# A change to a kernel

A Trainium2 kernel in raw Bass. Each change is traced through the code before it is run; then its result is given, and at the end why.

## The inputs

From the reference program:

~~~python
kernel_name = 'mk_adaln_d1_jaxref_r8_2db6c0'
_drawn_inputs = setup_inputs
def setup_inputs(seed: int=0):
    np.random.seed(seed)
    _w = jnp.asarray
    def _L0_attn_setup():
        import jax, jax.numpy as jnp
        import numpy as np
        BH = 32
        BW = 32
        key = jax.random.key(seed)
        k1, k2, k3, k4 = jax.random.split(key, 4)
        B, S, K, N = (2, 256, 512, 512)
        data = jax.random.normal(k1, (B, S, K), dtype=jnp.float32)
        weight = jax.random.normal(k2, (N, K), dtype=jnp.float32) * 0.02
        bias = jax.random.normal(k3, (N,), dtype=jnp.float32) * 0.02
        Nb, Kb = (N // BH, K // BW)
        block_on = jax.random.uniform(k4, (Nb, Kb)) < 0.3
        mask = jnp.repeat(jnp.repeat(block_on, BH, axis=0), BW, axis=1).astype(jnp.int32)
        return {'data': data, 'mask': mask, 'weight': weight, 'bias': bias}
    _L0_attn_in = _L0_attn_setup()
    def _L0_ffn_setup():
        import jax, jax.numpy as jnp
        import numpy as np
        DIM = 512
        HID = 1376
        R = 16
        SCALING = 32.0 / 16.0
        def _lora_linear(x, w, a, b):
            base = jnp.einsum('bsd,od->bso', x, w)
            low = jnp.einsum('bsr,or->bso', jnp.einsum('bsd,rd->bsr', x, a), b)
            return base + low * SCALING
        key = jax.random.key(seed)
        ks = jax.random.split(key, 10)
        s_in = 1.0 / np.sqrt(DIM)
        s_hid = 1.0 / np.sqrt(HID)
        return {'x': jax.random.normal(ks[0], (4, 256, DIM), jnp.float32), 'w1': jax.random.normal(ks[1], (HID, DIM), jnp.float32) * s_in, 'w3': jax.random.normal(ks[2], (HID, DIM), jnp.float32) * s_in, 'w2': jax.random.normal(ks[3], (DIM, HID), jnp.float32) * s_hid, 'lora_A1': jax.random.normal(ks[4], (R, DIM), jnp.float32) * s_in, 'lora_B1': jax.random.normal(ks[5], (HID, R), jnp.float32) * 0.02, 'lora_A3': jax.random.normal(ks[6], (R, DIM), jnp.float32) * s_in, 'lora_B3': jax.random.normal(ks[7], (HID, R), jnp.float32) * 0.02, 'lora_A2': jax.random.normal(ks[8], (R, HID), jnp.float32) * s_hid, 'lora_B2': jax.random.normal(ks[9], (DIM, R), jnp.float32) * 0.02}
    _L0_ffn_in = _L0_ffn_setup()
    _L0_c = _w((lambda *s: np.random.randn(*s).astype(np.float32) * 0.05)(2, 512))
    _L0_wmod = _w((lambda *s: np.random.randn(*s).astype(np.float32) * 0.05)(512, 6 * 512) * 512 ** (-0.5))
    _d = {'L0_attn_data': _L0_attn_in['data'], 'L0_attn_mask': _L0_attn_in['mask'], 'L0_attn_weight': _L0_attn_in['weight'], 'L0_attn_bias': _L0_attn_in['bias'], 'L0_ffn_w1': _L0_ffn_in['w1'], 'L0_ffn_w3': _L0_ffn_in['w3'], 'L0_ffn_w2': _L0_ffn_in['w2'], 'L0_ffn_lora_A1': _L0_ffn_in['lora_A1'], 'L0_ffn_lora_B1': _L0_ffn_in['lora_B1'], 'L0_ffn_lora_A3': _L0_ffn_in['lora_A3'], 'L0_ffn_lora_B3': _L0_ffn_in['lora_B3'], 'L0_ffn_lora_A2': _L0_ffn_in['lora_A2'], 'L0_ffn_lora_B2': _L0_ffn_in['lora_B2'], 'L0_c': _L0_c, 'L0_wmod': _L0_wmod}
    _x0 = _d['L0_attn_data']
    _d['L0_attn_data'] = jax.random.normal(jax.random.fold_in(jax.random.key(seed), 1), (2, 512, 512), dtype=_x0.dtype)
    del _x0
    return _d
def setup_inputs(seed=0):
    import zlib
    import numpy as np
    out = dict(_drawn_inputs(seed))
    spreads = {}
    factors = {'L0_attn_bias': 8.0}
    for name, (base, spread) in spreads.items():
        noise = np.random.default_rng([zlib.crc32(name.encode()), seed]).standard_normal(out[name].shape)
        drawn = base * np.exp(spread * noise) if base else spread * noise
        out[name] = jnp.asarray(drawn.astype(out[name].dtype))
    for name, factor in factors.items():
        out[name] = (out[name] * factor).astype(out[name].dtype)
    return out
~~~

## The kernel

This version passes the check below. Parts that the changes do not touch are left out, as marked.

~~~python
from contextlib import ExitStack
import numpy as np
import concourse.bass as bass
from concourse import mybir
P = 128
ALU = mybir.AluOpType
ACT = mybir.ActivationFunctionType
AX = mybir.AxisListType
F32 = mybir.dt.float32
F32R = mybir.dt.float32r
I32 = mybir.dt.int32
B, S, D, HID, R = 2, 512, 512, 1376, 16
# ... lines 13 to 16 left out
KT = D // P
T = S // P
TILES = B * T
NORMS = 2 * TILES
HT = -(-HID // P)
WIDTH = [min(P, HID - j * P) for j in range(HT)]
NB = D // BLOCK
HALF = D // 2
# ... lines 25 to 27 left out
QUAD = 32
SHIFT_A, SCALE_A, GATE_A, SHIFT_F, SCALE_F, GATE_F = range(6)
A2_COLS = -(-HT // 2) * P
# ... lines 31 to 38 left out
LORA_RAW = sum(hi - lo for lo, hi in LORA_CUTS[0:LORA_EARLY])
ROWS = 6
SELECT, UV_SELECT = 0, KT
KEEP_B = UV_SELECT + 2 * QUAD
KEEP_A, KEEP_UV, HALF_ON = KEEP_B + 1, KEEP_B + 2, KEEP_B + 3
CONST_COLS = HALF_ON + 2
# ... lines 45 to 50 stand in the diff
FIRST_MERGES = 2
# ... lines 52 to 61 stand in the diff
SIDE_JOBS = side_jobs()
SIDE = {job: n for n, job in enumerate(SIDE_JOBS)}
def build(nc, x, x_cols, mask, weight, bias, ffn, lora, c, wmod_ca, wmod_sa, wmod, identity, blocks, consts, out):
    x_rows = x.rearrange("(b p t) d -> b p t d", b=B, p=P)
    out_rows = out.rearrange("b (p t) d -> b p t d", p=P)
    wmod_rows = wmod.rearrange("(k p) n -> p k n", p=P)
    with ExitStack() as ctx:
        def sb(name, shape, dt=F32, at=ctx):
            return at.enter_context(nc.sbuf_tensor(name, shape, dt))
        def sem(name):
            return ctx.enter_context(nc.semaphore(name))
        xt = sb("xt", [P, B, T, D])
        ht_hi = [sb(f"ht_hi{b}", [P, KT, S], F32R) for b in range(B)]
        ht_lo = [sb(f"ht_lo{b}", [P, KT, S], F32R) for b in range(B)]
# ... lines 76 to 84 left out
        shift = sb("shift", [P, KT, B])
        one_plus = sb("one_plus", [P, KT, B])
        stats = sb("stats", [P, 2, 6])
        moments = sb("moments", [P, NORMS, 2])
# ... lines 89 to 91 left out
        def weight_tiles(js, at):
            for j in js:
                up_hi.append(sb(f"w13_hi{j}", [P, KT, 2, WIDTH[j]], F32R, at))
                up_lo.append(sb(f"w13_lo{j}", [P, KT, 2, WIDTH[j]], F32R, at))
                down_hi.append(sb(f"w2_hi{j}", [P, D], F32R, at))
                down_lo.append(sb(f"w2_lo{j}", [P, D], F32R, at))
        up_hi, up_lo, down_hi, down_lo = [], [], [], []
        weight_tiles(range(1), ctx)
        with ExitStack() as early:
# ... lines 101 to 121 left out
            hbuf = sb("hbuf", [P, 2, S], at=early)
# ... lines 123 to 125 left out
        weight_tiles(range(1, HT), ctx)
        bias_sb = gate_row
        mid = [wa[:, t] for t in range(T)] + [work[:, t] for t in range(T)]
        gate_row_a = [mask_sb[:, b].bitcast(F32) for b in range(B)]
        acc = [ctx.enter_context(nc.psum_tensor(f"acc{t}", [P, D], F32)) for t in range(T)]
        up_a = ctx.enter_context(nc.psum_tensor("up_a", [P, S], F32))
        up_b = ctx.enter_context(nc.psum_tensor("up_b", [P, S], F32))
# ... lines 133 to 174 left out
        sa_ready = sem("sa_ready")
# ... lines 176 to 179 left out
        uv_ready = sem("uv_ready")
# ... lines 181 to 184 left out
        norm_rows_ready = sem("norm_rows_ready")
# ... lines 186 to 192 left out
        gates_ready = sem("gates_ready")
        gate_spread = sem("gate_spread")
        gate_copied = sem("gate_copied")
        gate_row_loaded = [[sem(f"gate_row_loaded{n}_{b}") for b in range(B)] for n in range(2)]
        stats_ready = sem("stats_ready")
        moments_ready = sem("moments_ready")
        exponent_ready = sem("exponent_ready")
        variance_ready = sem("variance_ready")
# ... lines 201 to 207 stand in the diff
        attn_out = sem("attn_out")
        attn_gated = sem("attn_gated")
        x1_by_pool = sem("x1_by_pool")
        x1_by_dve = sem("x1_by_dve")
# ... lines 212 to 216 left out
        h1_out = sem("h1_out")
        silu_ready = sem("silu_ready")
        h3_out = sem("h3_out")
        g_ready = sem("g_ready")
# ... lines 221 to 233 left out
        def weight_parts(r):
            j, n = divmod(r, 3)
            if n < 2:
                half = slice(n * KT // 2, (n + 1) * KT // 2)
                src = raw[:, r % SLOTS, 0:KT * WIDTH[j]].rearrange("p (k m n) -> p k m n", k=KT // 2, m=2)
                return src, up_hi[j][:, half], up_lo[j][:, half]
            return raw[0:WIDTH[j], r % SLOTS], down_hi[j][0:WIDTH[j]], down_lo[j][0:WIDTH[j]]
        def lora_place(n):
            start = sum(hi - lo for lo, hi in LORA_CUTS[n // LORA_EARLY * LORA_EARLY:n])
            return lora_raw[:, start:start + LORA_CUTS[n][1] - LORA_CUTS[n][0]]
        def turn_bank(q):
# ... lines 245 to 250 stand in the diff
        def x2_done(n):
            by_pool = sum(m in X2_POOL for m in range(n + 1))
            return (x2_by_pool, by_pool) if n in X2_POOL else (x2_by_dve, n + 1 - by_pool)
        def gate_bank(n):
            return side[SIDE[("gate", 1)] % 2] if n else up_b
        def moments_bank(b):
            return side[SIDE[("moments", 1)] % 2] if b else up_b
        def load_gates(queue, n, b):
            dst = gate_row if n else gate_row_a[b]
            for q in range(KT):
                row = q * QUAD + b
                queue.dma_start(dst[:, q * P:(q + 1) * P],
# ... lines 263 to 266 left out
        def _(sp):
# ... lines 268 to 297 left out
            for r in range(3 * HT):
# ... lines 299 to 301 left out
                elif r == 4:
                    sp.wait_ge(gates_ready, 1)
# ... lines 304 to 311 left out
            for b in range(B):
                sp.wait_ge(*((down_gated, T) if b else (gates_ready, 2)))
# ... lines 314 to 319 left out
        def _(pool):
# ... lines 321 to 324 left out
            for n, power in enumerate((-0.5, 0.5)):
                nc.gpsimd.memset(exponent[:, n], power).then_inc(exponent_ready, 1)
            def root(n, count, deviation=False):
                pool.wait_ge(moments_ready, n + count)
                at = slice(n, n + count)
                nc.gpsimd.tensor_scalar(rstd[:, at], moments[:, at, 1], EPS, None, ALU.add
                                        ).then_inc(variance_ready, count)
                pool.wait_ge(variance_ready, n + count)
                if deviation:
                    nc.gpsimd.tensor_tensor(moments[:, at, 1], rstd[:, at], exponent[:, 1, 0:count], ALU.pow
# ... lines 335 to 338 left out
            def x_low(k):
                pool.wait_ge(x_high_ready[1], k + 1)
                nc.gpsimd.tensor_tensor(ht_lo[1][:, k], x_chunk(1, k), f32(ht_hi[1][:, k]), ALU.subtract
                                        ).then_inc(x_low_ready[1], 1)
            def low(t):
                pool.wait_ge(high_ready, KT + t + 1)
                src = work[:, t].rearrange("p (k s) -> p k s", k=KT)
                tile = (slice(None), slice(None), slice(t * P, (t + 1) * P))
                nc.gpsimd.tensor_tensor(ht_lo[1][tile], src, f32(ht_hi[1][tile]), ALU.subtract
                                        ).then_inc(low_by_pool, 1)
            def spread(j):
                w = WIDTH[j]
                pool.wait_ge(parts_ready, 1 if j < 2 else LORA_EARLY + 1)
                pool.wait_ge(half_on_ready, 1)
                if j:
                    pool.wait_ge(merge_out, 3 * (j - 1) + 2)
                for n in range(2):
                    nc.gpsimd.tensor_scalar(b13[:, n, 0:w],
                                            f32(parts[:, LORA_B13 + j * P:LORA_B13 + j * P + w]),
                                            half_on[:, n:n + 1], None, ALU.mult).then_inc(b13_ready, 1)
            def add_x1(i):
                pool.wait_ge(attn_gated, i + 1)
                t = ORDER[i]
                nc.gpsimd.tensor_tensor(xt[:, 0, t], mid[t], xt[:, 0, t], ALU.add).then_inc(x1_by_pool, 1)
            def add_x2(n):
                b, t = divmod(n, T)
                pool.wait_ge(down_gated, n + 1)
                nc.gpsimd.tensor_tensor(xt[:, b, t], work[:, t], xt[:, b, t], ALU.add).then_inc(x2_by_pool, 1)
# ... lines 367 to 369 left out
            for k in range(1, KT):
                x_low(k)
            for i in X1_POOL:
                add_x1(i)
# ... lines 374 to 381 stand in the diff
            root(3 * T, 2)
            spread(5)
            root(3 * T + 2, 2)
            spread(6)
            low(0)
            spread(7)
            low(1)
            spread(8)
            low(2)
            spread(9)
            low(3)
            spread(10)
# ... lines 394 to 397 left out
        def _(act):
# ... lines 399 to 408 left out
            def ca_evacuate(n):
# ... lines 410 to 413 left out
                nc.scalar.activation(mod_rows[0:rows, 0:P], up_b[0:rows, 0:P], ACT.Copy).then_inc(ca_rows_ready, 1)
            def sa_evacuate():
                act.wait_ge(sa_out, 1)
                act.wait_ge(ca_cols_out, 2)
                nc.scalar.activation(mod_rows[:, 0:P], up_b[:, 0:P], ACT.Copy).then_inc(sa_rows_ready, 1)
            def mod_evacuate():
                act.wait_ge(mod_out, 1)
                act.wait_ge(gates_ready, 1)
                nc.scalar.activation(mod_rows[:], up_b[:, 0:HALF], ACT.Copy).then_inc(mod_rows_ready, 1)
            def x_high(b, k):
                act.wait_ge(xc_loaded[b][k], 16)
                nc.scalar.activation(ht_hi[b][:, k], x_chunk(b, k), ACT.Copy).then_inc(x_high_ready[b], 1)
            def masked_weight_high(b, k):
                act.wait_ge(wa_masked, k + 1)
                act.wait_ge(ca_ready, 2 if k else 1)
                nc.scalar.activation(wa_hi[b][:, k], wa[:, k], ACT.Identity, scale=scale_col(b, k)
                                     ).then_inc(wa_high_ready[b], 1)
            def norm_rows_evacuate(b):
                act.wait_ge(norm_rows_out, b + 1)
                at = slice(b * QUAD, b * QUAD + ROWS)
                nc.scalar.activation(norm_rows[at], moments_bank(b)[at], ACT.Copy).then_inc(norm_rows_ready, 1)
            def uv_high():
                act.wait_ge(uv_selected, 1)
                nc.scalar.activation(uv_parts[:], up_a[0:2 * QUAD], ACT.Copy).then_inc(uv_high_ready, 1)
            def gate_abs(n):
                act.wait_ge(gate_out, n + 1)
                act.wait_ge(*((cols_out, 1) if n else (sa_cols_out, 1)))
                nc.scalar.activation(mod_rows[:, 0:P], gate_bank(n)[:, 0:P], ACT.Abs, scale=2.0
                                     ).then_inc(gate_abs_ready, 1)
            def high(q):
                act.wait_ge(turned, q + 1)
                act.wait_ge(cols_ready, 1)
                act.wait_ge(attn_out, T)
                nc.scalar.activation(ht_hi[0][:, q], turn_bank(q)[:], ACT.Identity, bias=shift[:, q, 0:1],
# ... lines 448 to 457 stand in the diff
                src = side[SIDE[("turn", t)] % 2]
                for k in range(KT):
# ... lines 460 to 467 stand in the diff
            def weight_high(r):
                act.wait_ge(merged, r + 1)
                src, dst, _ = weight_parts(r)
                nc.scalar.activation(dst, src, ACT.Copy).then_inc(w_high_ready, 1)
            def lora_high(n):
                lo, hi = LORA_CUTS[n]
                act.wait_ge(lora_loaded[n], 16)
                nc.scalar.activation(parts[:, lo:hi], lora_place(n), ACT.Copy).then_inc(parts_high_ready, 1)
# ... lines 476 to 488 left out
            masked_weight_high(1, 3)
            x_high(1, 0)
            sa_evacuate()
# ... lines 492 to 516 stand in the diff
            for s in range(B * HT):
                w = WIDTH[s % HT]
                more = s + 1 < HT
                act.wait_ge(h1_out, s + 1)
# ... lines 521 to 528 stand in the diff
                act.wait_ge(g_ready, s + 1)
                nc.scalar.activation(g_hi[s % 2][0:w], g[0:w], ACT.Copy).then_inc(g_high_ready, 1)
                if more:
# ... lines 532 to 537 stand in the diff
        def _(dve):
            nc.vector.memset(f32(g_hi[0][:]), 1.0).then_inc(warm_ready, 1)
            def moment(n, src):
                if n >= 2:
# ... lines 542 to 544 left out
                nc.vector.bn_aggr(moments[:, n], stats[:, n % 2]).then_inc(moments_ready, 1)
            def moment_a(b, t):
                dve.wait_ge(x_loaded[b][t], 16)
                moment(NORM_A[b] + t, xt[:, b, t])
            def norm(n, b, t):
                dve.wait_ge(rstd_ready, n + 1)
                nc.vector.tensor_scalar(work[:, t], xt[:, b, t], moments[:, n, 0:1], rstd[:, n:n + 1],
                                        ALU.subtract, ALU.mult).then_inc(normed, 1)
            def norm_parts(b):
                dve.wait_ge(deviation_ready, b + 1)
                at = slice(NORM_A[b], NORM_A[b] + T)
                dve.wait_ge(norm_cols_cleared, 1)
                cols = norm_cols[:, :, b * QUAD:b * QUAD + ROWS].rearrange("p t (v c) -> p t v c", v=2)
                nc.vector.tensor_copy(cols[:, :, :, 0:2], moments[:, at].unsqueeze(3).broadcast_to([P, T, 2, 2])
                                      ).then_inc(norm_high_ready, 1)
                dve.wait_ge(norm_high_ready, b + 1)
                nc.vector.tensor_tensor(cols[:, :, :, 2], moments[:, at], f32(cols[:, :, :, 0]), ALU.subtract
# ... lines 562 to 570 stand in the diff
                                        ).then_inc(x_low_ready[0], 1)
            def columns_ca(n):
                dve.wait_ge(uv_cols_cleared, 1)
                dve.wait_ge(ca_cols_out, n + 1)
                src = up_b[:, 2 * P:3 * P].rearrange("p (k r) -> p k r", k=KT)[:, 1:KT, 0:B] if n else up_b[:, P:P + B]
                scales = uv_cols[:, :, 0:2 * B].rearrange("p k (b v) -> p k b v", v=2)[:, :, :, 0]
                nc.vector.tensor_scalar(scales[:, 1:KT] if n else scales[:, 0], src, 1.0, None, ALU.add
                                        ).then_inc(ca_ready, 1)
            def columns_sa():
                dve.wait_ge(sa_cols_out, 1)
                shifts = uv_cols[:, :, 0:2 * B].rearrange("p k (b v) -> p k b v", v=2)[:, :, :, 1]
                nc.vector.tensor_copy(shifts, up_b[:, P:2 * P].rearrange("p (k r) -> p k r", k=KT)[:, :, 0:B]
                                      ).then_inc(sa_ready, 1)
            def columns_f():
                dve.wait_ge(cols_out, 1)
                src = up_b[:, 0:HALF].rearrange("p (c v h b) -> p v h c b", c=2, v=2, h=2)
                nc.vector.tensor_copy(shift[:].rearrange("p (h c) b -> p h c b", h=2), src[:, 0, :, :, 0:B])
                nc.vector.tensor_scalar(one_plus[:].rearrange("p (h c) b -> p h c b", h=2), src[:, 1, :, :, 0:B],
                                        1.0, None, ALU.add).then_inc(cols_ready, 1)
            def mask_sum(k):
                dve.wait_ge(mask_loaded[k], 16)
                nc.vector.tensor_reduce(mask_part[:, k * NB:(k + 1) * NB],
                                        mask_sb[:, k].rearrange("p (n c) -> p n c", c=BLOCK),
                                        AX.X, ALU.add).then_inc(mask_summed, 1)
            def mask_weight(k):
                blocks = slice(k * NB, (k + 1) * NB)
                dve.wait_ge(mask_out, k + 1)
                nc.vector.tensor_scalar(block_on[:, blocks], up_a[:, blocks], 0.0, None, ALU.is_gt
# ... lines 599 to 602 left out
                nc.vector.tensor_tensor(tile, tile, block_on[:, blocks].unsqueeze(2).broadcast_to([P, NB, BLOCK]),
                                        ALU.mult).then_inc(wa_masked, 1)
            def masked_weight_low(b, k):
                dve.wait_ge(wa_high_ready[b], k + 1)
                nc.vector.scalar_tensor_tensor(wa_lo[b][:, k], wa[:, k], scale_col(b, k), f32(wa_hi[b][:, k]),
                                               ALU.mult, ALU.subtract).then_inc(wa_low_ready[b], 1)
            def uv_sum():
                dve.wait_ge(uv_out, 1)
                dve.wait_ge(bias_loaded, 16 * B)
                nc.vector.tensor_tensor(uv_rows[:], up_a[:], bias_sb[:], ALU.add).then_inc(uv_rows_ready, 1)
            def uv_split():
                dve.wait_ge(uv_high_ready, 1)
                dve.wait_ge(const_loaded, 16)
                nc.vector.scalar_tensor_tensor(uv_parts[:], f32(uv_parts[:]), const[0:2 * QUAD, KEEP_UV:KEEP_UV + 1],
                                               up_a[0:2 * QUAD], ALU.mult, ALU.add).then_inc(uv_ready, 1)
            def gates_of(n):
                dst = (gates_a, gates_f)[n]
                dve.wait_ge(gate_abs_ready, n + 1)
                nc.vector.tensor_scalar(dst[:], gate_bank(n)[:, 0:P], 0.0, -0.5, ALU.is_ge, ALU.add
                                        ).then_inc(gate_sign_ready, 1)
                dve.wait_ge(gate_sign_ready, n + 1)
                nc.vector.scalar_tensor_tensor(dst[:], mod_rows[:, 0:P], 2 * GATE_MIN, dst[:], ALU.max, ALU.mult
                                               ).then_inc(gates_ready, 1)
            def lora_part(n):
                lo, hi = LORA_CUTS[n]
                keep = KEEP_A if n in LORA_A else KEEP_B
                dve.wait_ge(parts_high_ready, n + 1)
                nc.vector.scalar_tensor_tensor(parts[:, lo:hi], f32(parts[:, lo:hi]), const[:, keep:keep + 1],
                                               lora_place(n), ALU.mult, ALU.add).then_inc(parts_ready, 1)
            def attn_gate(b, i):
                t = ORDER[i]
                dve.wait_ge(attn_out, b * T + i + 1)
                dve.wait_ge(rstd_ready, NORM_A[b] + T)
                if b:
                    dve.wait_ge(gate_row_loaded[0][b], 16 * KT)
                    dve.wait_ge(turned, KT)
                else:
                    dve.wait_ge(gate_copied, 1)
                n = NORM_A[b] + t
                nc.vector.scalar_tensor_tensor(mid[b * T + t], attn[b][t][:], rstd[:, n:n + 1], gate_row_a[b],
                                               ALU.mult, ALU.mult).then_inc(attn_gated, 1)
            def add_x1(b, i):
                t = ORDER[i]
                dve.wait_ge(attn_gated, b * T + i + 1)
                nc.vector.tensor_tensor(xt[:, b, t], mid[b * T + t], xt[:, b, t], ALU.add).then_inc(x1_by_dve, 1)
            def merge(r):
                src, _, _ = weight_parts(r)
                rows = WIDTH[r // 3] if r % 3 == 2 else P
                cols = D if r % 3 == 2 else KT * WIDTH[r // 3]
# ... lines 652 to 654 left out
                nc.vector.scalar_tensor_tensor(w, merge_bank(r)[0:rows, 0:cols], SCALING, w,
                                               ALU.mult, ALU.add).then_inc(merged, 1)
            def weight_low(r):
                src, high, low_part = weight_parts(r)
                dve.wait_ge(w_high_ready, r + 1)
                nc.vector.tensor_tensor(low_part, src, f32(high), ALU.subtract).then_inc(w_ready, 1)
            def down_end(n):
                b, t = divmod(n, T)
# ... lines 663 to 666 left out
                nc.vector.tensor_tensor(work[:, t], acc[t][:], gate_row[:], ALU.mult).then_inc(down_gated, 1)
# ... lines 668 to 670 left out
                nc.vector.tensor_tensor(xt[:, b, t], work[:, t], xt[:, b, t], ALU.add).then_inc(x2_by_dve, 1)
# ... lines 672 to 690 left out
            for t in range(T):
                moment_a(0, t)
            masked_weight_low(1, 1)
            norm_parts(0)
# ... lines 695 to 711 stand in the diff
                if i == 1:
                    columns_f()
            merge(0)
            for i in range(2):
                norm(NORM_F[0] + i, 0, ORDER[i])
            merge(1)
            for i in range(2, T):
                norm(NORM_F[0] + i, 0, ORDER[i])
# ... lines 720 to 734 stand in the diff
                more = s + 1 < HT
                if s + 1 <= HT:
                    weight_low(3 * (s + 1) - 1)
                if more:
                    merge(3 * (s + 1))
                    merge(3 * (s + 1) + 1)
                    weight_low(3 * (s + 1))
# ... lines 742 to 747 stand in the diff
                if more:
                    merge(3 * (s + 1) + 2)
                dve.wait_ge(g_high_ready, s + 1)
# ... lines 751 to 758 stand in the diff
                    for i in range(T):
                        add_x1(1, i)
                elif s in (2, 3):
                    for t in (2 * s - 4, 2 * s - 3):
                        dve.wait_ge(x1_by_dve, T - len(X1_POOL) + ORDER.index(t) + 1)
# ... lines 764 to 767 left out
                if s == HT:
                    for n in range(T):
                        down_end(n)
            for n in range(T, TILES):
                down_end(n)
        @block.tensor
        def _(pe):
# ... lines 775 to 781 stand in the diff
                        pe.wait_ge(norm_rows_ready, 2)
# ... lines 783 to 789 stand in the diff
            def turn(q):
                pe.wait_ge(normed, T)
                if q == 0:
                    pe.wait_ge(merged, FIRST_MERGES)
                elif q == 2:
                    pe.wait_ge(attn_gated, T)
                dst = turn_bank(q)
                for t in range(T):
                    last = nc.tensor.transpose(dst[:, t * P:(t + 1) * P], work[:, t, q * P:(q + 1) * P], ident[:])
                last.then_inc(turned, 1)
            def turn_tile(t):
                dst = free_side(("turn", t))
                pe.wait_ge(normed, T + t + 1)
                for k in range(KT):
                    last = nc.tensor.transpose(dst[:, k * P:(k + 1) * P], work[:, t, k * P:(k + 1) * P], ident[:])
                last.then_inc(turned, 1)
            def rows_ca(n):
                pe.wait_ge(ca_loaded[n], 16)
                for k in range(KT):
                    for q in range(1, KT) if n else (0,):
                        last = nc.tensor.matmul(up_b[q * QUAD:(q + 1) * QUAD, 0:P], silu_c[:, k], ca_sb[:, q, k],
                                                start=(k == 0), stop=(k == KT - 1))
                last.then_inc(ca_out, 1)
            def columns_ca(n):
                pe.wait_ge(ca_rows_ready, n + 1)
                rows = P if n else QUAD
                nc.tensor.transpose(up_b[:, (n + 1) * P:(n + 1) * P + rows], mod_rows[0:rows, 0:P],
                                    ident[0:rows, 0:rows]).then_inc(ca_cols_out, 1)
            def rows_sa():
                pe.wait_ge(sa_loaded, 16)
                pe.wait_ge(ca_ready, 2)
                for k in range(KT):
                    for q in range(KT):
                        last = nc.tensor.matmul(up_b[q * QUAD:(q + 1) * QUAD, 0:P], silu_c[:, k],
                                                sa_sb[:, k, q * P:(q + 1) * P], start=(k == 0), stop=(k == KT - 1))
                last.then_inc(sa_out, 1)
            def columns_sa():
                pe.wait_ge(sa_rows_ready, 1)
                nc.tensor.transpose(up_b[:, P:2 * P], mod_rows[:, 0:P], ident[:]).then_inc(sa_cols_out, 1)
            def uv():
                pe.wait_ge(sa_ready, 1)
                pe.wait_ge(block_on_ready, KT)
                pe.wait_ge(wa_masked, KT)
                for k in range(KT):
                    last = nc.tensor.matmul(up_a[k * QUAD:(k + 1) * QUAD], uv_cols[:, k], wa[:, k],
                                            start=True, stop=True)
                last.then_inc(uv_out, 1)
            def uv_select():
                pe.wait_ge(uv_rows_ready, 1)
                pe.wait_ge(const_loaded, 16)
                nc.tensor.matmul(up_a[0:2 * QUAD], const[:, UV_SELECT:UV_SELECT + 2 * QUAD], uv_rows[:],
# ... lines 841 to 846 stand in the diff
                                               f32(norm_cols[:, t, 0:b * QUAD + ROWS]), ident[:])
# ... lines 848 to 854 stand in the diff
                        last = nc.tensor.matmul(up_b[q * QUAD:(q + 1) * QUAD, 0:HALF], silu_c[:, k],
                                                wmod_sb[:, k, at:at + HALF], start=(k == 0), stop=(k == KT - 1))
                last.then_inc(mod_out, 1)
            def columns_f():
                pe.wait_ge(mod_rows_ready, 1)
                for c in range(2):
                    last = nc.tensor.transpose(up_b[:, c * P:(c + 1) * P], mod_rows[:, c * P:(c + 1) * P], ident[:])
                last.then_inc(cols_out, 1)
            def gate_rows(n):
                at = ((GATE_F if n else GATE_A) - GATE_A) * D
                dst = free_side(("gate", 1)) if n else up_b
                if n:
# ... lines 867 to 873 stand in the diff
                                                wmod_sb[:, k, at + q * P:at + (q + 1) * P],
                                                start=(k == 0), stop=(k == KT - 1))
# ... lines 876 to 884 stand in the diff
            def mask_blocks(k):
                blocks = slice(k * NB, (k + 1) * NB)
                pe.wait_ge(mask_summed, k + 1)
                if k:
                    pe.wait_ge(block_on_ready, k)
                nc.tensor.matmul(up_a[:, blocks], block_ones[:], mask_part[:, blocks],
                                 start=True, stop=True).then_inc(mask_out, 1)
            def attend(b, k, m, tiles):
# ... lines 893 to 895 left out
                elif m == 1:
# ... lines 897 to 899 left out
                h, w = ((ht_hi, wa_hi), (ht_hi, wa_lo), (ht_lo, wa_hi))[m]
                for t in tiles:
                    if b and k == 0 and m == 0 and t in ORDER[0:2]:
                        pe.wait_ge(attn_gated, ORDER.index(t) + 1)
                    nc.tensor.matmul(attn[b][t][:], h[b][:, k, t * P:(t + 1) * P], w[b][:, k],
                                     start=(k == 0 and m == 0), stop=False)
            def attend_end(b):
                pe.wait_ge(norm_rows_ready, b + 1)
                pe.wait_ge(uv_ready, 1)
                rows = slice(b * QUAD, b * QUAD + ROWS)
                for t in ORDER:
                    nc.tensor.matmul(attn[b][t][:], norm_rows[rows, t * P:(t + 1) * P], uv_parts[rows],
                                     start=False, stop=True).then_inc(attn_out, 1)
            def merge(r):
                j, n = divmod(r, 3)
                w = WIDTH[j]
# ... lines 916 to 922 stand in the diff
                if n < 2:
                    pe.wait_ge(b13_ready, 2 * (j + 1))
                    for k in range(KT // 2):
                        at = LORA_A13 + (n * KT // 2 + k) * P
                        last = nc.tensor.matmul(dst[:, k * 2 * w:(k + 1) * 2 * w], parts[:, at:at + P],
                                                b13[:, :, 0:w], start=True, stop=True)
                else:
                    if j == 2:
                        pe.wait_ge(parts_ready, len(LORA_CUTS))
# ... lines 932 to 952 stand in the diff
                pe.wait_ge(g_low_ready, s + 1)
                pe.wait_ge(w_ready, 3 * j + 3)
                if j == 0:
# ... lines 956 to 959 left out
                last = nc.tensor.matmul(acc[t][:], lo, down_hi[j][0:w], start=False, stop=(j == HT - 1))
                if j == HT - 1:
                    last.then_inc(down_out, 1)
# ... lines 963 to 993 left out
            attend(1, 0, 1, first)
            columns_sa()
            attend(1, 1, 0, first)
# ... lines 997 to 1011 stand in the diff
            for m in range(3):
                attend(1, 0, m, last_two)
            mod_rows_f()
# ... lines 1015 to 1024 left out
            for q in range(KT):
                turn(q)
            for s in range(B * HT):
                more = s + 1 < HT
# ... lines 1029 to 1053 stand in the diff
                down(B * HT - 1, t)
def launch_inputs(x, mask, weight, bias, w1, w3, w2, a1, b1, a3, b3, a2, b2, c, wmod):
    def by_feature(m):
        return m.reshape(KT, P, -1).transpose(1, 0, 2)
    ffn = np.zeros((3 * HT, P, D), np.float32)
    for j, w in enumerate(WIDTH):
        both = np.stack([by_feature(up[j * P:j * P + w].T) for up in (w1, w3)], axis=2)
# ... lines 1061 to 1065 left out
    for n, (a, b) in enumerate(((a1, b1), (a3, b3))):
# ... lines 1067 to 1070 left out
    for j, w in enumerate(WIDTH):
# ... lines 1072 to 1120 left out
~~~

## The check

Each version is built for the chip and then run in the instruction-level simulator with its race detector on. The run must end, and the outputs must be finite and agree with the reference within bounds. A version can fail by a data race, a semaphore race, a deadlock, NaN or inf, wrong values, a read of memory that it has not written, or a refusal by the build. The simulator fills memory that was never written with NaN and refuses most reads of bytes that still belong to an earlier tile.

## Change 1, to the kernel above

~~~diff
--- before.py
+++ after.py
@@ -45,6 +45,7 @@
 ORDER = (2, 3, 0, 1)
 NORM_A, NORM_F = (0, 2 * T), (T, 3 * T)
 X1_POOL = (0, 1)
+WHOLE_DVE = (0, 1)
 X2_POOL = (0, 1, 2, T, T + 2)
 STEP_TURN = {4: 0, 5: 1, 6: 2, 7: 3}
 MERGES = [("merge", r) for r in range(3 * HT)]
@@ -52,10 +53,9 @@
 def side_jobs():
     jobs = [MERGES[2]]
     for s in range(HT):
+        jobs += MERGES[3 * (s + 1):3 * (s + 2)]
         if s == 0:
-            jobs += [("moments", 1)] + MERGES[3:5] + [("gate", 1), MERGES[5]]
-        else:
-            jobs += MERGES[3 * (s + 1):3 * (s + 2)]
+            jobs += [("gate", 1), ("moments", 1)]
         if s in STEP_TURN:
             jobs.append(("turn", STEP_TURN[s]))
     return jobs
@@ -201,7 +201,8 @@
         rstd_ready = sem("rstd_ready")
         normed = sem("normed")
         turned = sem("turned")
-        h_ready = sem("h_ready")
+        h_by_act = sem("h_by_act")
+        h_by_dve = sem("h_by_dve")
         high_ready = sem("high_ready")
         low_by_pool = sem("low_by_pool")
         low_by_dve = sem("low_by_dve")
@@ -245,6 +246,9 @@
             return (up_a, up_b, side[0], side[1])[q]
         def merge_bank(r):
             return (up_b, up_a)[r] if r < FIRST_MERGES else side[SIDE[("merge", r)] % 2]
+        def h_done(q):
+            by_dve = sum(n in WHOLE_DVE for n in range(q + 1))
+            return (h_by_dve, by_dve) if q in WHOLE_DVE else (h_by_act, q + 1 - by_dve)
         def x1_done(i):
             by_pool = sum(m in X1_POOL for m in range(i + 1))
             return (x1_by_pool, by_pool) if i in X1_POOL else (x1_by_dve, i + 1 - by_pool)
@@ -374,8 +378,8 @@
             spread(0)
             root(T, 2)
             root(T + 2, 2)
+            spread(1)
             root(2 * T, T, True)
-            spread(1)
             spread(2)
             spread(3)
             spread(4)
@@ -448,10 +452,9 @@
                                      scale=one_plus[:, q, 0:1]).then_inc(high_ready, 1)
             def whole(q):
                 act.wait_ge(high_ready, q + 1)
-                if q >= 2:
-                    act.wait_ge(low_by_dve, q - 1)
+                act.wait_ge(low_by_dve, q - 1)
                 nc.scalar.activation(hbuf[:, q % 2], turn_bank(q)[:], ACT.Identity, bias=shift[:, q, 0:1],
-                                     scale=one_plus[:, q, 0:1]).then_inc(h_ready, 1)
+                                     scale=one_plus[:, q, 0:1]).then_inc(h_by_act, 1)
             def modulate_tile(t):
                 act.wait_ge(turned, KT + t + 1)
                 act.wait_ge(cols_ready, 1)
@@ -460,8 +463,8 @@
                     last = nc.scalar.activation(
                         work[:, t, k * P:(k + 1) * P], src[:, k * P:(k + 1) * P], ACT.Identity,
                         bias=shift[:, k, 1:2], scale=one_plus[:, k, 1:2])
-                last.then_inc(h_ready, 1)
-                act.wait_ge(h_ready, KT + t + 1)
+                last.then_inc(h_by_act, 1)
+                act.wait_ge(*h_done(KT + t))
                 act.wait_ge(attn_out, TILES)
                 nc.scalar.activation(ht_hi[1][:, :, t * P:(t + 1) * P], work[:, t].rearrange("p (k s) -> p k s", k=KT),
                                      ACT.Copy).then_inc(high_ready, 1)
@@ -492,25 +495,22 @@
             x_high(1, 1)
             x_high(1, 2)
             x_high(1, 3)
+            gate_abs(0)
             norm_rows_evacuate(0)
-            gate_abs(0)
             uv_high()
+            act.wait_ge(gate_spread, 1)
+            nc.scalar.activation(gate_row_a[0], up_b[:], ACT.Copy).then_inc(gate_copied, 1)
             lora_high(0)
-            act.wait_ge(gate_spread, 1)
-            nc.scalar.activation(gate_row_a[0], up_a[:], ACT.Copy).then_inc(gate_copied, 1)
             lora_high(1)
             mod_evacuate()
             weight_high(0)
             lora_high(2)
             weight_high(1)
-            high(0)
-            high(1)
-            whole(0)
-            high(2)
-            high(3)
-            whole(1)
-            whole(2)
-            whole(3)
+            for q in range(KT):
+                high(q)
+            for q in range(KT):
+                if q not in WHOLE_DVE:
+                    whole(q)
             weight_high(2)
             for n in range(LORA_EARLY, len(LORA_CUTS)):
                 lora_high(n)
@@ -521,8 +521,6 @@
                 if s:
                     act.wait_ge(g_low_ready, s)
                 nc.scalar.activation(g[0:w], up_a[0:w], ACT.Silu).then_inc(silu_ready, 1)
-                if s == 0:
-                    norm_rows_evacuate(1)
                 if more:
                     weight_high(3 * (s + 1))
                     weight_high(3 * (s + 1) + 1)
@@ -532,6 +530,7 @@
                     weight_high(3 * (s + 1) + 2)
                 if s == 0:
                     gate_abs(1)
+                    norm_rows_evacuate(1)
                 if s in STEP_TURN:
                     modulate_tile(STEP_TURN[s])
         @block.vector
@@ -562,9 +561,13 @@
                                         ).then_inc(norm_cols_ready, 1)
             def low(q):
                 dve.wait_ge(high_ready, q + 1)
-                dve.wait_ge(h_ready, q + 1)
+                dve.wait_ge(*h_done(q))
                 nc.vector.tensor_tensor(ht_lo[0][:, q], hbuf[:, q % 2], f32(ht_hi[0][:, q]), ALU.subtract
                                         ).then_inc(low_by_dve, 1)
+            def whole(q):
+                dve.wait_ge(high_ready, q + 1)
+                nc.vector.tensor_scalar(hbuf[:, q % 2], turn_bank(q)[:], one_plus[:, q, 0:1], shift[:, q, 0:1],
+                                        ALU.mult, ALU.add).then_inc(h_by_dve, 1)
             def x_low(k):
                 dve.wait_ge(x_high_ready[0], k + 1)
                 nc.vector.tensor_tensor(ht_lo[0][:, k], x_chunk(0, k), f32(ht_hi[0][:, k]), ALU.subtract
@@ -695,17 +698,17 @@
             columns_sa()
             masked_weight_low(1, 2)
             uv_sum()
+            gates_of(0)
             masked_weight_low(1, 3)
-            gates_of(0)
             uv_split()
             nc.vector.tensor_copy(half_on[:], const[:, HALF_ON:HALF_ON + 2]).then_inc(half_on_ready, 1)
-            lora_part(0)
             for i in range(T):
                 attn_gate(0, i)
-            lora_part(1)
             for i in range(T):
                 if i not in X1_POOL:
                     add_x1(0, i)
+            lora_part(0)
+            lora_part(1)
             for i in range(T):
                 dve.wait_ge(*x1_done(i))
                 moment(NORM_F[0] + i, xt[:, 0, ORDER[i]])
@@ -720,15 +723,10 @@
             weight_low(0)
             weight_low(1)
             lora_part(2)
-            moment_a(1, 0)
-            low(0)
-            moment_a(1, 1)
-            low(1)
-            moment_a(1, 2)
-            low(2)
-            moment_a(1, 3)
-            low(3)
-            norm_parts(1)
+            for q in range(KT):
+                if q in WHOLE_DVE:
+                    whole(q)
+                low(q)
             merge(2)
             for s in range(B * HT):
                 w = WIDTH[s % HT]
@@ -742,6 +740,12 @@
                     weight_low(3 * (s + 1) + 1)
                 if s == 0:
                     lora_part(LORA_EARLY)
+                    for t in range(T):
+                        moment_a(1, t)
+                    norm_parts(1)
+                elif s == 1:
+                    for i in range(T):
+                        attn_gate(1, i)
                 dve.wait_ge(silu_ready, s + 1)
                 dve.wait_ge(h3_out, s + 1)
                 nc.vector.tensor_tensor(g[0:w], up_b[0:w], g[0:w], ALU.mult).then_inc(g_ready, 1)
@@ -751,8 +755,6 @@
                 nc.vector.tensor_tensor(g_lo[s % 2][0:w], g[0:w], f32(g_hi[s % 2][0:w]),
                                         ALU.subtract).then_inc(g_low_ready, 1)
                 if s == 0:
-                    for i in range(T):
-                        attn_gate(1, i)
                     gates_of(1)
                     lora_part(LORA_EARLY + 1)
                 elif s == 1:
@@ -775,7 +777,7 @@
             def free_side(job):
                 n = SIDE[job]
                 if n < 2:
-                    pe.wait_ge(h_ready, KT - 1 + n)
+                    pe.wait_ge(*h_done(2 + n))
                 else:
                     kind, index = SIDE_JOBS[n - 2]
                     if kind == "moments":
@@ -783,7 +785,7 @@
                     elif kind == "gate":
                         pe.wait_ge(gates_ready, 2)
                     elif kind == "turn":
-                        pe.wait_ge(h_ready, KT + index + 1)
+                        pe.wait_ge(*h_done(KT + index))
                     else:
                         pe.wait_ge(merged, index + 1)
                 return side[n % 2]
@@ -841,6 +843,8 @@
                                  start=True, stop=True).then_inc(uv_selected, 1)
             def turn_moments(b):
                 pe.wait_ge(norm_cols_ready, b + 1)
+                if not b:
+                    pe.wait_ge(gates_ready, 1)
                 dst = free_side(("moments", 1)) if b else up_b
                 for t in range(T):
                     last = nc.tensor.transpose(dst[0:b * QUAD + ROWS, t * P:(t + 1) * P],
@@ -848,7 +852,7 @@
                 last.then_inc(norm_rows_out, 1)
             def mod_rows_f():
                 pe.wait_ge(wmod_f_loaded, 16)
-                pe.wait_ge(gates_ready, 1)
+                pe.wait_ge(gate_copied, 1)
                 for k in range(KT):
                     for q in range(4):
                         at = ((SHIFT_F, SCALE_F)[q // 2] - GATE_A) * D + q % 2 * HALF
@@ -867,7 +871,7 @@
                     pe.wait_ge(wmod_gf_loaded, 16)
                 else:
                     pe.wait_ge(wmod_ga_loaded, 16)
-                    pe.wait_ge(norm_rows_ready, 1)
+                    pe.wait_ge(sa_ready, 1)
                 for k in range(KT):
                     for q in range(KT):
                         last = nc.tensor.matmul(dst[q * QUAD:(q + 1) * QUAD, 0:P], silu_c[:, k],
@@ -876,9 +880,9 @@
                 last.then_inc(gate_out, 1)
             def spread_gate():
                 pe.wait_ge(gates_ready, 1)
-                pe.wait_ge(uv_ready, 1)
+                pe.wait_ge(norm_rows_ready, 1)
                 for q in range(KT):
-                    last = nc.tensor.matmul(up_a[:, q * P:(q + 1) * P],
+                    last = nc.tensor.matmul(up_b[:, q * P:(q + 1) * P],
                                             const[:, SELECT + q:SELECT + q + 1].broadcast_to([P, P]),
                                             gates_a[:], start=True, stop=True)
                 last.then_inc(gate_spread, 1)
@@ -916,7 +920,7 @@
                 if r == 0:
                     pe.wait_ge(cols_ready, 1)
                 elif r == 1:
-                    pe.wait_ge(gate_copied, 1)
+                    pe.wait_ge(uv_ready, 1)
                 else:
                     free_side(("merge", r))
                 dst = merge_bank(r)
@@ -932,21 +936,30 @@
                     at, b2 = LORA_A2 + (j // 2) * P, LORA_B2 + j % 2 * D
                     last = nc.tensor.matmul(dst[0:w], parts[:, at:at + w], parts[:, b2:b2 + D], start=True, stop=True)
                 last.then_inc(merge_out, 1)
-            def up(s, n, dst, signal):
+            def up_high(s, n, dst):
                 b, j = divmod(s, HT)
                 w = WIDTH[j]
                 pe.wait_ge(w_high_ready, 3 * j + 2)
-                for m, (w_part, h) in enumerate([(up_hi, ht_hi), (up_lo, ht_hi), (up_hi, ht_lo)]):
+                for m, w_part in enumerate((up_hi, up_lo)):
                     if m == 1:
                         pe.wait_ge(w_ready, 3 * j + 2)
                     for k in range(KT):
                         if s == 0 and m == 0:
                             pe.wait_ge(high_ready, k + 1)
-                        elif s == 0 and m == 2:
-                            pe.wait_ge(low_by_dve, k + 1)
-                        last = nc.tensor.matmul(dst[0:w], w_part[j][:, k, n], h[b][:, k],
-                                                start=(m == 0 and k == 0), stop=(m == 2 and k == KT - 1))
+                        nc.tensor.matmul(dst[0:w], w_part[j][:, k, n], ht_hi[b][:, k],
+                                         start=(m == 0 and k == 0), stop=False)
+            def up_rest(s, n, dst, signal):
+                b, j = divmod(s, HT)
+                w = WIDTH[j]
+                for k in range(KT):
+                    if s == 0:
+                        pe.wait_ge(low_by_dve, k + 1)
+                    last = nc.tensor.matmul(dst[0:w], up_hi[j][:, k, n], ht_lo[b][:, k],
+                                            start=False, stop=(k == KT - 1))
                 last.then_inc(signal, 1)
+            def up(s, n, dst, signal):
+                up_high(s, n, dst)
+                up_rest(s, n, dst, signal)
             def down(s, t):
                 b, j = divmod(s, HT)
                 w = WIDTH[j]
@@ -997,15 +1010,15 @@
             attend(1, 1, 1, first)
             uv()
             attend(1, 0, 2, first)
-            turn_moments(0)
+            gate_rows(0)
             attend(1, 2, 0, first)
             uv_select()
+            turn_moments(0)
             attend(1, 1, 2, first)
-            gate_rows(0)
             attend(1, 2, 1, first)
+            spread_gate()
             attend(1, 3, 0, first)
             attend_end(0)
-            spread_gate()
             attend(1, 3, 1, first)
             attend(1, 2, 2, first)
             attend(1, 3, 2, first)
@@ -1029,25 +1042,34 @@
                 if s == HT:
                     pe.wait_ge(high_ready, KT + T)
                     pe.wait_ge(low_by_pool, T)
-                pe.wait_ge(*((silu_ready, s) if s else (h_ready, 1)))
-                up(s, 0, up_a, h1_out)
-                if s == 0:
+                pe.wait_ge(*((silu_ready, s) if s else h_done(0)))
+                if s:
+                    up(s, 0, up_a, h1_out)
+                else:
+                    up_high(0, 0, up_a)
+                    pe.wait_ge(*h_done(1))
+                    up_high(0, 1, up_b)
+                    up_rest(0, 0, up_a, h1_out)
                     pe.wait_ge(parts_ready, LORA_EARLY)
                     merge(2)
-                    turn_moments(1)
+                if s == 1:
+                    attend_end(1)
                 if more:
                     merge(3 * (s + 1))
                     merge(3 * (s + 1) + 1)
-                pe.wait_ge(*((g_ready, s) if s else (h_ready, 2)))
-                up(s, 1, up_b, h3_out)
-                if s == 0:
-                    attend_end(1)
-                    gate_rows(1)
+                if s:
+                    pe.wait_ge(g_ready, s)
+                    up(s, 1, up_b, h3_out)
+                else:
+                    up_rest(0, 1, up_b, h3_out)
                 for t in range(T):
                     if s:
                         down(s - 1, t)
                     if t == 1 and more:
                         merge(3 * (s + 1) + 2)
+                if s == 0:
+                    gate_rows(1)
+                    turn_moments(1)
                 if s in STEP_TURN:
                     turn_tile(STEP_TURN[s])
             for t in range(T):
~~~

### Trace

**Step 1, inventory in diff order.**
- `WHOLE_DVE = (0, 1)`; `side_jobs` puts merges 3, 4, 5 first, then `("gate", 1)`, `("moments", 1)`.
- `h_ready` splits into `h_by_act` and `h_by_dve`; `h_done(q)` picks one with a count.
- Pool: `spread(1)` moves before `root(2 * T, T, True)`.
- ACT: `whole` only for q = 2, 3; `modulate_tile` signals `h_by_act`; `gate_abs(0)` precedes `norm_rows_evacuate(0)`; the gate copy reads `up_b`; all `high` precede `whole`; `norm_rows_evacuate(1)` moves to the end of s = 0.
- DVE: new `whole(q)` into `hbuf`; `gates_of(0)` and `lora_part(0)`, `(1)` move; `moment_a(1, t)` and `norm_parts(1)` move into s = 0, `attn_gate(1, i)` into s = 1.
- PE: `free_side` uses `h_done`; changed waits in `turn_moments`, `mod_rows_f`, `gate_rows`, `spread_gate`, `merge(1)`; `up` is split; `gate_rows(1)`, `turn_moments(1)`, `attend_end(1)` move later.

**Step 2, `h_done` counts.** q = 0 gives (`h_by_dve`, 1), q = 1 gives 2. q = 2 gives (`h_by_act`, 3 - 2 = 1), q = 3 gives 2. q = KT + t gives t + 3. ACT increments for `whole(2)`, `whole(3)`, then each tile: 1, 2, 3 + t. Every count is met by exactly one prefix of one engine's increments.

**Step 3, `hbuf` and operands.** Is a half overwritten early? DVE runs whole(0), low(0), whole(1), low(1), low(2), low(3). ACT `whole(2)` waits `low_by_dve` 1, `whole(3)` waits 2, so each slot has been read. low(2) waits `h_by_act` 1, low(3) waits 2. The DVE `tensor_scalar` takes one PSUM tensor and two fp32 `[P, 1]` scalars, writing SBUF: legal. `one_plus` and `shift` come from DVE itself, where program order does not give visibility, but `high_ready` is raised by ACT after `act.wait_ge(cols_ready, 1)`, which covers them. The arithmetic, times `one_plus` plus `shift`, equals the ACT form.

**Step 4, banks of the turn phase.** Do ACT and DVE read one bank together? DVE `whole(0)` reads `up_a` after high_ready 1, while ACT moves on to `up_b`; `whole(1)` needs high_ready 2. Later ACT reads are of `side`. PE overwrites `up_a` after `h_done(0)` and `up_b` after `h_done(1)`. merge(2) takes side[0] after `h_done(2)`, merge(3) side[1] after `h_done(3)`. No pair is left unordered.

**Step 5, split `up` at s = 0.** `up_high(0, 0)` opens `up_a` with start at k = 0; `up_high(0, 1)` opens `up_b`; the rests use `start=False` and stop at k = 3. The open groups lie in different banks, so neither start clears the other's bits. `h1_out` needs low_by_dve 4, which needs only ACT whole(2), (3) and DVE. ACT reaches them before `weight_high(2)`, whose merge(2) PE issues after the rest. This closes without a cycle.

**Step 6, `up_b` early.** `gate_rows(0)` overwrites columns 0:P. ACT's read ended at `sa_rows_ready`, waited by PE `columns_sa`; DVE's read of P:2P ends at `sa_ready` 1, the new wait. `gate_abs(0)` and `gates_of(0)` read; `turn_moments(0)` waits `gates_ready` 1. ACT evacuates rows 0:6; `spread_gate` waits `norm_rows_ready` 1. ACT copies the bank; `mod_rows_f` waits `gate_copied` 1. `const` was waited in `uv_select`, issued earlier on PE. All transitions of the bank are covered.

**Step 7, `up_a` early.** `spread_gate` has left it. `uv_select` is read by `uv_high` and then `uv_split`; `merge(1)` now waits `uv_ready` 1, which follows both reads. `turn(0)` waits merged 2.

**Step 8, early order for a deadlock.** DVE reaches `gates_of(0)` after `uv_sum`, which needs PE `uv()`, issued before `gate_rows(0)`. ACT `gate_abs(0)` needs gate_out 1 and sa_cols_out 1, both issued earlier. PE `uv_select` precedes `turn_moments(0)`; ACT then evacuates and runs `uv_high`; DVE finishes `masked_weight_low(1, 3)` and `uv_split`; `attend_end(0)` needs `uv_ready`. `attend(1, 3, 1)` comes after. DVE `attn_gate(0, i)` needs `gate_copied`, which ACT gives before `lora_high(0)`, and `lora_part(0)` now follows. `attn_gate(0)` writes `wa`, last read by ACT in `masked_weight_high(1, 3)` and by PE `uv`, both behind DVE waits. No engine waits on its own later work.

**Step 9, side ring.** Jobs: merge2 = 0, merge3 = 1, merge4 = 2, merge5 = 3, gate = 4, moments = 5, merge6 = 6, merge7 = 7. PE issues merge 2, 3, 4, 5, `gate_rows(1)`, `turn_moments(1)`, 6, 7, 8: identical. Gate takes side[0] after merged 5; moments side[1] after merged 6; merge6 waits `gates_ready` 2; merge7 waits `norm_rows_ready` 2.

**Step 10, s = 0 across engines.** merges 3 and 4 need b13_ready 4; Pool `spread(1)` waits only merge_out 2 and parts_ready 1, and now precedes the root that waits moments_ready 3T = 12. DVE does merges 3, 4, `lora_part(3)` if LORA_EARLY is 3, four moments, then `norm_parts(1)` waits `deviation_ready` 2, which Pool can give. DVE then forms g, merges 5, splits g. ACT does weight_high(5), `gate_abs(1)`, `norm_rows_evacuate(1)`; PE supplies the two banks after merged 5 and merged 6. Moment indices still run T..2T-1, then 2T..3T-1.

**Step 11, s = 1.** PE: up, `attend_end(1)` with norm_rows_ready 2, merges 6, 7. b13_ready 6 comes from `spread(2)` after merge_out 5 and the fourth part. DVE merges 6, 7 and then gates batch 1: attn_out 8, rstd_ready 12, turned 4. Its target `work` was read by the four turns. `down(0, t)` starts on the accumulators in this step; its j == 0 waits are left out, but DVE's `attn_gate(1, i)` waits on nothing behind the downs, so either order of waits can progress. `add_x1(1, i)` follows. Middle step s = 4: `turn_tile(0)` signals, ACT adds to h_by_act 3, and `h_done(4)` asks 3. At s = 7, the count is 6. At s = 11, HT, `high_ready` KT + T = 8 is unchanged.

**Step 12, overlaid weights.** Tiles for j ≥ 1 reuse the `early` region. `hbuf` is dead before weight_high(3), since h1_out follows low_by_dve 4. j = 2 writes follow merge(6), hence `attend_end(1)`. The j = 1 writes can now run beside `norm_parts(1)` and `turn_moments(1)`, and the `w2` tile of j = 1 beside `gate_rows(1)` and `attend_end(1)`. Whether `norm_cols`, `norm_rows`, `uv_parts` or `wmod_sb` lie in those 12 KiB depends on left-out allocation lines; no printed line shows an overlap.

**Step 13, weighing.** No printed line yields a fault. The riskiest new access is `spread_gate` and its copy in `up_b`, closed by `pe.wait_ge(norm_rows_ready, 1)` before and `pe.wait_ge(gate_copied, 1)` after. The residual risk is the unseen placement of step 12, which could show as a data race. The forecast is a pass.

Verdict before the run: it passes the check (chance of passing: 85 in 100).

### Result

The version passed the check.

## Why change 1 passed

A near version failed with a semaphore race:

~~~text
SemaphoreRace: DVE (I-798) waits for semaphore $204 h_ready >= 2, which can be met by DVE (I-795) (incremented it to 2) and also by Activation (I-406) (incremented it to 3): on hardware the wait may pass after either.
~~~

From that version to this one (the hunks that bear on the fault; 6 others are left out):

~~~diff
--- before.py
+++ after.py
@@ -203,5 +202,6 @@
         normed = sem("normed")
         turned = sem("turned")
-        h_ready = sem("h_ready")
+        h_by_act = sem("h_by_act")
+        h_by_dve = sem("h_by_dve")
         high_ready = sem("high_ready")
         low_by_pool = sem("low_by_pool")
@@ -247,4 +247,7 @@
         def merge_bank(r):
             return (up_b, up_a)[r] if r < FIRST_MERGES else side[SIDE[("merge", r)] % 2]
+        def h_done(q):
+            by_dve = sum(n in WHOLE_DVE for n in range(q + 1))
+            return (h_by_dve, by_dve) if q in WHOLE_DVE else (h_by_act, q + 1 - by_dve)
         def x1_done(i):
             by_pool = sum(m in X1_POOL for m in range(i + 1))
@@ -449,7 +452,8 @@
                                      scale=one_plus[:, q, 0:1]).then_inc(high_ready, 1)
             def whole(q):
+                act.wait_ge(high_ready, q + 1)
                 act.wait_ge(low_by_dve, q - 1)
                 nc.scalar.activation(hbuf[:, q % 2], turn_bank(q)[:], ACT.Identity, bias=shift[:, q, 0:1],
-                                     scale=one_plus[:, q, 0:1]).then_inc(h_ready, 1)
+                                     scale=one_plus[:, q, 0:1]).then_inc(h_by_act, 1)
             def modulate_tile(t):
                 act.wait_ge(turned, KT + t + 1)
@@ -558,5 +562,5 @@
             def low(q):
                 dve.wait_ge(high_ready, q + 1)
-                dve.wait_ge(h_ready, q + 1)
+                dve.wait_ge(*h_done(q))
                 nc.vector.tensor_tensor(ht_lo[0][:, q], hbuf[:, q % 2], f32(ht_hi[0][:, q]), ALU.subtract
                                         ).then_inc(low_by_dve, 1)
@@ -564,5 +568,5 @@
                 dve.wait_ge(high_ready, q + 1)
                 nc.vector.tensor_scalar(hbuf[:, q % 2], turn_bank(q)[:], one_plus[:, q, 0:1], shift[:, q, 0:1],
-                                        ALU.mult, ALU.add).then_inc(h_ready, 1)
+                                        ALU.mult, ALU.add).then_inc(h_by_dve, 1)
             def x_low(k):
                 dve.wait_ge(x_high_ready[0], k + 1)
@@ -1039,10 +1043,10 @@
                     pe.wait_ge(high_ready, KT + T)
                     pe.wait_ge(low_by_pool, T)
-                pe.wait_ge(*((silu_ready, s) if s else (h_ready, 1)))
+                pe.wait_ge(*((silu_ready, s) if s else h_done(0)))
                 if s:
                     up(s, 0, up_a, h1_out)
                 else:
                     up_high(0, 0, up_a)
-                    pe.wait_ge(h_ready, 2)
+                    pe.wait_ge(*h_done(1))
                     up_high(0, 1, up_b)
                     up_rest(0, 0, up_a, h1_out)
~~~

The easiest place to break is the count of finished `hbuf` halves, because the change splits their making between two engines: DVE makes q = 0 and 1, and ACT makes q = 2 and 3.

The near version had both engines increment one `h_ready`. Its message says that DVE's wait for `h_ready >= 2` can be met by a DVE increment to 2 and also by an Activation increment to 3. The pair is likely DVE `whole(1)` and ACT `whole(2)`, with `low(1)` waiting. ACT `whole(2)` waits only for `act.wait_ge(low_by_dve, q - 1)`, which is 1, so nothing orders it after DVE `whole(1)`. The count could reach 2 while slot 1 is still being written.

The deciding rule comes from the message: a wait must not be open to an increment of another engine that it did not count and that is ordered neither after the wait nor after the increments that it counted. Here `.then_inc(h_by_dve, 1)` and `.then_inc(h_by_act, 1)` keep the engines apart, and `h_done` returns (`h_by_dve`, 1), (`h_by_dve`, 2), (`h_by_act`, 1) and (`h_by_act`, 2) for q = 0 to 3. Each semaphore has one incrementing engine, and `low(q)` and the PE waits use these pairs.

On a chip. No chip run of this version is shown, and a pass in the simulator leaves that open.

The trace in hindsight. The forecast was right. Step 2 decided it: each target is met by increments of one engine, and its counts recompute, t + 3 for tiles included. Step 3 supplies the slot reuse, with waits of 1 and 2 on `low_by_dve`.

Step 8 is false where it says `wa` was "last read by ACT in `masked_weight_high(1, 3)`". DVE's own `masked_weight_low(1, 3)` reads `wa[:, k]` later, after `dve.wait_ge(wa_high_ready[b], k + 1)`; DVE's `uv_split` follows it and raises `uv_ready`, `attend_end(0)` waits for that and raises `attn_out`, and `attn_gate(0, i)` waits for `attn_out`. The conclusion stands.

Step 10 is false where it says that `spread(1)` "waits only merge_out 2 and parts_ready 1": it also has `pool.wait_ge(half_on_ready, 1)`, which `spread(0)` has already passed.

Step 12 is false where it says that the j = 1 writes can run beside `norm_parts(1)` and `turn_moments(1)`. DVE issues `weight_low(3)` and `weight_low(4)` before `norm_parts(1)`, and they wait for ACT's `weight_high(3)` and `weight_high(4)`, so the `w13` writes come first. Only the `w2` tile of j = 1 can be written beside `turn_moments(1)`, and not beside `norm_parts(1)`: `weight_high(5)` waits for DVE's `merge(5)`, which comes after it.

Step 12 left the overlay of the `early` region open on left-out allocation lines, and step 11 left out the j == 0 waits of `down`. The result settles both for the simulator only.

To carry over. When a change splits the producers of one counted buffer between two engines, list for each wait which engine's increments can reach its value. Unless each increment that the wait does not count is ordered after the wait or after the increments that it counts, give each engine its own semaphore and recount every target.
